# A change to a kernel

A Trainium2 kernel in Tile for eight cores. Each change is traced through the code before it is run; then its result is given, and at the end why.

## The inputs

From the reference program:

~~~python
kernel_name = 'mk_cond_seq_d2_seqx_r4_2fb039'
~~~

The reference program's inputs, by name, type and shape, before any split over the cores:

~~~text
x: bfloat16 [32, 256, 256]
cond_1024: bfloat16 [32, 256]
L0_cond_norm1_w: bfloat16 [256]
L0_cond_film1_w: bfloat16 [256, 512]
L0_cond_film1_b: bfloat16 [512]
L0_cond_q_w: bfloat16 [256, 256]
L0_cond_q_b: bfloat16 [256]
L0_cond_k_w: bfloat16 [256, 256]
L0_cond_k_b: bfloat16 [256]
L0_cond_v_w: bfloat16 [256, 256]
L0_cond_v_b: bfloat16 [256]
L0_cond_proj_w: bfloat16 [256, 256]
L0_cond_proj_b: bfloat16 [256]
L0_cond_norm2_w: bfloat16 [256]
L0_cond_film2_w: bfloat16 [256, 512]
L0_cond_film2_b: bfloat16 [512]
L0_cond_mlp_w1: bfloat16 [256, 1024]
L0_cond_mlp_b1: bfloat16 [1024]
L0_cond_mlp_w2: bfloat16 [1024, 256]
L0_cond_mlp_b2: bfloat16 [256]
L1_cond_w_ada: bfloat16 [256, 1536]
L1_cond_b_ada: bfloat16 [1536]
L1_cond_w_qkv: bfloat16 [256, 768]
L1_cond_w_proj: bfloat16 [256, 256]
L1_cond_b_proj: bfloat16 [256]
L1_cond_w_mlp1: bfloat16 [256, 1024]
L1_cond_b_mlp1: bfloat16 [1024]
L1_cond_w_mlp2: bfloat16 [1024, 256]
L1_cond_b_mlp2: bfloat16 [256]
~~~

## The kernel

This version passes the check below.

~~~python
from contextlib import ExitStack
from concourse import mybir
from concourse.libnrt import PhysicalAddress
from concourse.masks import make_identity
from concourse.replica_groups import get_dma_mask_from_physical, logical_to_physical_core_id
F32 = mybir.dt.float32
BF = mybir.dt.bfloat16
AF = mybir.ActivationFunctionType
ALU = mybir.AluOpType
AX = mybir.AxisListType
POOL = mybir.EngineType.Pool
NOSYNC = mybir.DependencyInfo(mybir.DependencyClass.NoSync, mybir.DependencyReason.DATA)
NB = 4
T = 256
EPS = 1e-6
def input_shard_spec():
    c = ("core_a", "core_b", "hbm")
    return {"x": (c, None, None), "cond_1024": (c, None)}
LAT = {"T": 190, "A": 190, "V": 150, "P": 150, "D": 0}
SAME = {"T": 0, "A": 140, "V": 100, "P": 60}
TABLE_LOAD = 1283
SCARCE = {"T": 1, "A": 1, "V": 1, "P": 0.2}
SLACK = 0.5
class Slot:
    def __init__(self, plan, kind):
        self.plan, self.kind, self.left, self.end, self.bank = plan, kind, 0, 0.0, None
    def f32(self):
        b = self.plan.psum[:, self.bank, :]
        return b
    def pair(self):
        return self.plan.psum[:, self.bank : self.bank + 2, :]
    def bf16(self):
        return self.plan.psum[:, self.bank, :].bitcast(BF)
class Op:
    __slots__ = ("opts", "fn", "deps", "users", "slot", "phase", "bonus", "prio", "lift", "gate", "start", "end", "eng", "first", "idx")
class Plan:
    KINDS = {
        "any": [(b,) for b in (4, 5, 6, 7, 0, 1, 2, 3)],
        "up": [(b,) for b in (0, 1, 2, 3)],
        "one": [(b,) for b in (4, 5, 6, 7)],
        "pair": [(0, 1), (2, 3)],
    }
    def __init__(self, psum):
        self.psum, self.ops, self.writer, self.lift = psum, [], {}, 0
    def slot(self, kind):
        return Slot(self, kind)
    def op(self, opts, fn, r=(), w=(), slot=None, phase=None, gate=None, bonus=0, after=()):
        o = Op()
        o.opts = dict(opts) if not isinstance(opts, tuple) else {opts[0]: opts[1]}
        o.fn, o.slot, o.phase, o.bonus, o.lift, o.gate = fn, slot, phase, bonus, self.lift, gate
        o.deps = []
        for k in r:
            for d in self.writer[k]:
                if d not in o.deps:
                    o.deps.append(d)
        for d in after:
            if d not in o.deps:
                o.deps.append(d)
        for k in w:
            self.writer.setdefault(k, []).append(o)
        o.users, o.start, o.end, o.eng = [], None, None, None
        o.idx = len(self.ops)
        o.first = False
        if slot is not None:
            if not slot.left:
                o.first = True
            slot.left += 1
        for d in o.deps:
            d.users.append(o)
        self.ops.append(o)
        return o
    def load(self, key, t):
        o = self.op(("D", 0), None, w=(key,))
        o.start = o.end = t
        o.eng = "D"
    def order(self):
        phases, gates, work = {}, {}, {}
        for o in self.ops:
            if o.phase is not None:
                phases[o.phase] = phases.get(o.phase, 0) + 1
                work[o.phase] = work.get(o.phase, TABLE_LOAD) + min(o.opts.values())
            if o.gate is not None:
                gates[o.gate] = gates.get(o.gate, 0) + 1
        for o in reversed(self.ops):
            c = min(o.opts.values())
            rest = max([u.prio + LAT[min(o.opts, key=o.opts.get)] for u in o.users], default=0)
            if o.phase is not None:
                rest = max(rest, sum(w for p, w in work.items() if p > o.phase))
            o.prio = c + o.bonus + rest
        holders = [None] * 8
        cur_phase = min(phases)
        free = {"T": 0.0, "A": 0.0, "V": 0.0, "P": 0.0}
        waiting = {o: sum(1 for d in o.deps if d.eng is None) for o in self.ops if o.eng is None}
        ready = [o for o, n in waiting.items() if n == 0]
        for o in self.ops:
            o.prio += o.lift
        done = []
        def slot_time(o):
            best = None
            for banks in self.KINDS[o.slot.kind]:
                t = 0.0
                for b in banks:
                    h = holders[b]
                    if h is not None:
                        if h.left:
                            t = None
                            break
                        t = max(t, h.end)
                if t is not None and (best is None or t < best[0]):
                    best = (t, banks)
            return best
        while ready:
            urgent = max(o.prio for o in ready)
            best_by_eng = {}
            for o in ready:
                if o.phase is not None and o.phase > cur_phase:
                    continue
                if o.gate is not None and any(n for g, n in gates.items() if g < o.gate):
                    continue
                sl = None
                if o.first:
                    sl = slot_time(o)
                    if sl is None:
                        continue
                ways = []
                for e, c in o.opts.items():
                    t = free[e]
                    for d in o.deps:
                        t = max(t, d.end + (LAT[d.eng] if d.eng != e else SAME[e]))
                    if sl:
                        t = max(t, sl[0] + 200)
                    ways.append((t + c, t, e, c))
                limit = min(ways)[0] + SLACK * (urgent - o.prio)
                _, t, e, c = min((x for x in ways if x[0] <= limit), key=lambda x: (SCARCE[x[2]] * x[3], x[0]))
                key = (max(t, free[e] + 40), -o.prio, o.idx)
                if e not in best_by_eng or key < best_by_eng[e][0]:
                    best_by_eng[e] = (key, o, t, c, sl)
            assert best_by_eng, "no operation can start"
            e = min(best_by_eng, key=lambda x: best_by_eng[x][2])
            _, o, t, c, sl = best_by_eng[e]
            o.start, o.end, o.eng = t, t + c, e
            free[e] = o.end
            if o.phase is not None:
                phases[o.phase] -= 1
                if not phases[o.phase]:
                    later = [p for p in phases if p > cur_phase]
                    if o.phase == cur_phase and later:
                        cur_phase = min(later)
                        sw = Op()
                        sw.start, sw.eng, sw.idx, sw.fn = free["A"], "A", o.idx, self.tables[cur_phase]
                        free["A"] += TABLE_LOAD
                        sw.end = free["A"]
                        done.append(sw)
            if o.gate is not None:
                gates[o.gate] -= 1
            if o.slot is not None:
                if o.first:
                    o.slot.bank = sl[1][0]
                    for b in sl[1]:
                        holders[b] = o.slot
                o.slot.left -= 1
                o.slot.end = max(o.slot.end, o.end)
            done.append(o)
            ready.remove(o)
            for u in o.users:
                waiting[u] -= 1
                if not waiting[u]:
                    ready.append(u)
        assert not any(waiting.values()), "operations left over"
        return sorted(done, key=lambda o: (o.start, o.idx))
    def issue(self, keep_warm):
        first = True
        for o in self.order():
            if o.eng == "T" and first:
                keep_warm(int((o.start - 500.0) / 107))
                first = False
            o.fn(o.eng)
            if self.mark is not None and o is self.mark:
                self.at_mark()
def act_cost(n, ptrs=0, sbuf=False):
    return 50 + 0.8333 * n + 93 * ptrs + (43 if sbuf else 0)
COPY32 = {"A": 477, "V": 598}
COPY16 = {"V": 331, "A": 477}
MM = 131
def kernel(tc, ins, outs):
    nc = tc.nc
    out = outs[0]
    with ExitStack() as es:
        cst = es.enter_context(tc.sbuf_pool(name="cst", bufs=1))
        act = es.enter_context(tc.sbuf_pool(name="act", bufs=1))
        wk = es.enter_context(tc.sbuf_pool(name="wk", bufs=4))
        ps = es.enter_context(tc.psum_pool(name="ps", bufs=1))
        psum = ps.tile([128, 8, 512], F32, name="psum")
        pl = Plan(psum)
        ident = cst.tile([128, 128], BF, name="ident")
        make_identity(nc, ident[:])
        xtok = [act.tile([128, 2, 256], BF, name=f"xtok{b}") for b in range(NB)]
        stA = cst.tile([14, 128], BF, name="stA")
        stC = cst.tile([6, 128], BF, name="stC")
        stB = cst.tile([40, 128], BF, name="stB")
        wt = {}
        dma = {"sp": 300.0, "act": 550.0, "pool": 1800.0, "bus": 0.0}
        def arrive(key, q, issue, nbytes):
            dma[q] += issue
            dma["bus"] = max(dma["bus"], dma[q]) + nbytes / 340.0
            pl.load(key, dma["bus"] + 950)
        def load_x(b):
            nc.sync.dma_start(out=xtok[b][:], in_=ins["x"][b].rearrange("(t p) d -> p t d", p=128))
            arrive(f"x{b}", "sp", 720, 131072)
        def load_w(key, rows, cols):
            t = cst.tile([128, rows // 128, cols], BF, name=key)
            nc.sync.dma_start(out=t[:], in_=ins[key][:, :].rearrange("(k p) n -> p k n", p=128))
            arrive(key, "sp", 720, rows * cols * 2)
            wt[key] = t
        def load_v(st, key, row, n, q):
            eng = {"sp": nc.sync, "act": nc.scalar, "pool": nc.gpsimd}[q]
            eng.dma_start(out=st[row : row + n, :], in_=ins[key][:].rearrange("(r c) -> r c", c=128))
            arrive({id(stA): "stA", id(stB): "stB", id(stC): "stC"}[id(st)], q, 720, n * 256)
        load_x(0)
        nc.scalar.dma_start(out=stA[0:8, :], in_=ins["cond_1024"][:, :].rearrange("b (f c) -> (b f) c", c=128))
        arrive("stA", "act", 720, 2048)
        load_v(stA, "L0_cond_film1_b", 10, 4, "act")
        nc.scalar.preload_act_table_set("natural_log_exp_and_others")
        load_w("L0_cond_film1_w", 256, 512)
        load_w("L0_cond_q_w", 256, 256)
        load_v(stA, "L0_cond_norm1_w", 8, 2, "sp")
        load_w("L0_cond_k_w", 256, 256)
        load_x(1)
        load_v(stC, "L0_cond_q_b", 0, 2, "pool")
        load_v(stC, "L0_cond_v_b", 2, 2, "pool")
        load_v(stC, "L0_cond_proj_b", 4, 2, "pool")
        load_x(2)
        load_x(3)
        load_w("L0_cond_v_w", 256, 256)
        load_w("L0_cond_proj_w", 256, 256)
        load_v(stB, "L0_cond_norm2_w", 0, 2, "sp")
        load_v(stB, "L0_cond_film2_b", 2, 4, "sp")
        load_w("L0_cond_film2_w", 256, 512)
        load_v(stB, "L0_cond_mlp_b1", 6, 8, "sp")
        load_v(stB, "L0_cond_mlp_b2", 14, 2, "sp")
        load_v(stB, "L1_cond_b_ada", 16, 12, "sp")
        load_v(stB, "L1_cond_b_proj", 28, 2, "sp")
        load_v(stB, "L1_cond_b_mlp1", 30, 8, "sp")
        load_v(stB, "L1_cond_b_mlp2", 38, 2, "sp")
        load_w("L0_cond_mlp_w1", 256, 1024)
        load_w("L0_cond_mlp_w2", 1024, 256)
        load_w("L1_cond_w_ada", 256, 1536)
        load_w("L1_cond_w_qkv", 256, 768)
        load_w("L1_cond_w_proj", 256, 256)
        load_w("L1_cond_w_mlp1", 256, 1024)
        load_w("L1_cond_w_mlp2", 1024, 256)
        onesm = cst.tile([128, 128], BF, name="onesm")
        nc.vector.memset(onesm[:], 1.0 / 256.0)
        heads = cst.tile([128, 8], F32, name="heads")
        nc.vector.tensor_reduce(heads[:], ident[:].rearrange("p (h c) -> p h c", c=16), axis=AX.X, op=ALU.add)
        epst = cst.tile([128, 1], F32, name="epst")
        nc.vector.memset(epst[:], EPS)
        zero = cst.tile([128, 1], F32, name="zero")
        nc.vector.memset(zero[:], 0.0)
        one = cst.tile([128, 1], F32, name="one")
        nc.vector.memset(one[:], 1.0)
        mhalf = cst.tile([128, 2], F32, name="mhalf")
        nc.vector.memset(mhalf[:], -0.5)
        vts = []
        for b in range(NB):
            vt = act.tile([128, 2, 16, 17], BF, name=f"vt{b}")
            nc.vector.memset(vt[:, :, :, 16:17], 1.0)
            vts.append(vt)
        pes = [act.tile([128, 2, 2, T], BF, name=f"pe{i}") for i in range(8)]
        ms = cst.tile([128, NB, 2], F32, name="ms")
        rs1 = cst.tile([128, NB, 2], F32, name="rs1")
        vecA = cst.tile([128, 14], F32, name="vecA")
        vecC = cst.tile([128, 6], F32, name="vecC")
        condT = cst.tile([128, NB, 2], BF, name="condT")
        vec = cst.tile([128, 40], F32, name="vec")
        qvb = cst.tile([128, 4], BF, name="qvb")
        cbias = cst.tile([128, 4], F32, name="cbias")
        sgm = cst.tile([128, 8], F32, name="sgm")
        siluT = cst.tile([128, NB, 2], BF, name="siluT")
        ada = cst.tile([128, 12, NB], F32, name="ada")
        sh1, sc1, ga1, sh2, sc2, ga2 = (ada[:, 2 * i : 2 * i + 2] for i in range(6))
        gb1 = cst.tile([128, 2, NB], F32, name="gb1")
        gb2 = cst.tile([128, 2, NB], F32, name="gb2")
        st1 = cst.tile([128, 4, NB], F32, name="st1")
        st2 = cst.tile([128, 4, NB], F32, name="st2")
        w2d = {n: cst.tile([128, 2, 256], BF, name=n) for n in ("wqT", "wkT", "wvT", "G", "Wvp")}
        def tiles(name):
            return [act.tile([128, 2, T], BF, name=f"{name}{b}") for b in range(NB)]
        xe, xo, he, ho, kT, qT, ys, zs = (tiles(n) for n in ("xe", "xo", "he", "ho", "kT", "qT", "y", "zt"))
        gs = [act.tile([128, 8, 2, T], BF, name=f"g{i}") for i in range(2)]
        land = [act.tile([128, 7, 2, 256], BF, name=f"land{b}") for b in range(NB)]
        tmp = {}
        def new(name, b, shape=(128, 2, T), dtype=BF):
            t = wk.tile(list(shape), dtype, name=name)
            tmp[name, b] = t
            return t
        def copy(e, o, i):
            if e == "A":
                nc.scalar.activation(o, i, AF.Copy)
            else:
                nc.vector.tensor_copy(o, i)
        def flat(ap):
            return ap.rearrange("p a c -> p (a c)")
        def affine(e, o, i, scale, shift):
            if e == "A":
                nc.scalar.activation(o, i, AF.Identity, bias=shift, scale=scale)
            else:
                (nc.vector if e == "V" else nc.gpsimd).tensor_scalar(o, i, scale, shift, ALU.mult, ALU.add)
        def mm(o, lhsT, rhs, start, stop, **kw):
            nc.tensor.matmul(o, lhsT, rhs, start=start, stop=stop, **kw)
        def linear_fm(s, w, col, h):
            p = s.f32()
            for m in range(2):
                for k in range(2):
                    mm(p[:, m * T : (m + 1) * T], w[:, k, col + m * 128 : col + (m + 1) * 128], h[:, k, :], k == 0, k == 1)
        def linear_tm(s, h, w):
            p = s.f32()
            for t in range(2):
                for k in range(2):
                    mm(p[:, t * 256 : (t + 1) * 256], h[:, k, t * 128 : (t + 1) * 128], w[:, k], k == 0, k == 1)
        def pe_op(cost, fn, r, w, slot=None, **kw):
            return pl.op(("T", cost), lambda e: fn(), r, w, slot, **kw)
        def transpose4(s, src, off=0):
            p = s.bf16()[:, 0:512].rearrange("p (a t) -> p a t", a=2)
            for a in range(2):
                for b in range(2):
                    nc.tensor.transpose(p[:, a, b * 128 : (b + 1) * 128], src[:, b, a * 128 : (a + 1) * 128], ident[:])
        def half16(s):
            return s.bf16()[:, 0:512].rearrange("p (a t) -> p a t", a=2)
        def half32(s):
            return s.f32().rearrange("p (a t) -> p a t", a=2)
        def norm(tag, b, x, xkeys, h, hkey, scale, shift, skeys, center, kind):
            s = pl.slot(kind)
            if center:
                def mean():
                    for k in range(2):
                        mm(s.f32()[:, 0:T], onesm[:], x[:, k, :], k == 0, k == 1)
                pe_op(2 * MM, mean, xkeys, (f"{tag}mean{b}",), s)
                def sub(e):
                    nc.vector.tensor_tensor(
                        new("xc", b)[:], x[:], s.f32()[:, 0:T].unsqueeze(1).broadcast_to([128, 2, T]), ALU.subtract
                    )
                pl.op({"V": 602}, sub, (f"{tag}mean{b}",), (f"{tag}xc{b}",), s)
                src, ck = (lambda: tmp["xc", b]), (f"{tag}xc{b}",)
            else:
                src, ck = (lambda: x), tuple(xkeys)
            def sq(e):
                a, o = src(), new("sq", b)
                if e == "A":
                    nc.scalar.activation(o[:], a[:], AF.Square)
                else:
                    (nc.vector if e == "V" else nc.gpsimd).tensor_tensor(o[:], a[:], a[:], ALU.mult)
            pl.op({"P": 1107, "V": 335, "A": 520}, sq, ck, (f"{tag}sq{b}",))
            def stat():
                for t in range(2):
                    for k in range(2):
                        mm(
                            s.f32()[:, 256 + t : 257 + t], tmp["sq", b][:, k, t * 128 : (t + 1) * 128], onesm[:, 0:1],
                            k == 0, k == 1,
                        )
            pe_op(100, stat, (f"{tag}sq{b}",), (f"{tag}st{b}",), s)
            def var(e):
                nc.vector.tensor_scalar(new("var", b, (128, 2), F32)[:], s.f32()[:, 256:258], EPS, None, ALU.add)
            pl.op({"V": 67}, var, (f"{tag}st{b}",), (f"{tag}var{b}",), s)
            def rstd(e):
                nc.gpsimd.tensor_tensor(new("rstd", b, (128, 2))[:], tmp["var", b][:], mhalf[:], ALU.pow)
            pl.op({"P": 664}, rstd, (f"{tag}var{b}",), (f"{tag}rs{b}",))
            def spread():
                for t in range(2):
                    mm(
                        s.f32()[:, t * 128 : (t + 1) * 128],
                        tmp["rstd", b][:, t : t + 1].broadcast_to([128, 128]), ident[:], True, True,
                    )
            pe_op(132, spread, (f"{tag}rs{b}",) + ck, (f"{tag}bc{b}",), s)
            pl.op(
                {"A": 263, "V": 331}, lambda e: copy(e, new("bc", b, (128, T))[:], s.f32()[:, 0:T]),
                (f"{tag}bc{b}",), (f"{tag}bs{b}",), s,
            )
            def scaled(e):
                (nc.vector if e == "V" else nc.gpsimd).tensor_tensor(
                    new("xn", b)[:], src()[:], tmp["bc", b][:].unsqueeze(1).broadcast_to([128, 2, T]), ALU.mult
                )
            pl.op({"V": 335, "P": 1107}, scaled, (f"{tag}bs{b}",) + ck, (f"{tag}xn{b}",))
            for f in range(2):
                def mod(e, f=f):
                    affine(e, h[:, f, :], tmp["xn", b][:, f, :], scale[:, f, b : b + 1], shift[:, f, b : b + 1])
                pl.op({"P": 527, "V": 256, "A": 492}, mod, (f"{tag}xn{b}",) + skeys, (hkey,))
        def columns(name, st, n, dst):
            s = pl.slot("any")
            pe_op(60, lambda: nc.tensor.transpose(s.bf16()[:, 0:n], st[:], ident[0:n, 0:n]), (name,), (name + "T",), s)
            pl.op({"V": 79}, lambda e: nc.vector.tensor_copy(dst[:], s.bf16()[:, 0:n]), (name + "T",), ("vec" + name,), s)
            return s
        def cond_linear(key, w, src, n, skey):
            s = pl.slot("any")
            def go():
                for m in range(n):
                    for k in range(2):
                        mm(
                            s.f32()[:, m * NB : (m + 1) * NB], w[:, k, m * 128 : (m + 1) * 128], src[:, :, k],
                            k == 0, k == 1,
                        )
            pe_op(50 * n, go, (key, skey), (key + "p",), s)
            return s, lambda: s.f32()[:, 0 : n * NB].rearrange("p (m b) -> p m b", b=NB)
        def film(key, bias, nw, vkey, st, okey):
            s, p = cond_linear(key, wt[key], condT, 4, "condT")
            def go(e):
                nc.vector.tensor_tensor(st[:], p(), bias.unsqueeze(2).broadcast_to([128, 4, NB]), ALU.add)
                nc.vector.scalar_tensor_tensor(
                    st[:, 0:2], st[:, 0:2], 1.0, nw.unsqueeze(2).broadcast_to([128, 2, NB]), ALU.add, ALU.mult
                )
            pl.op({"V": 290}, go, (key + "p", vkey), (okey,), s)
        sA = columns("stA", stA, 14, vecA)
        pl.op(
            {"V": 69}, lambda e: nc.vector.tensor_copy(condT[:].rearrange("p b f -> p (b f)"), sA.bf16()[:, 0:8]),
            ("stAT",), ("condT",), sA,
        )
        film("L0_cond_film1_w", vecA[:, 10:14], vecA[:, 8:10], "vecstA", st1, "st1")
        def transposed(key, name):
            s = pl.slot("any")
            pe_op(264, lambda: transpose4(s, wt[key]), (key,), (name + "p",), s)
            pl.op(COPY16, lambda e: copy(e, w2d[name][:], half16(s)), (name + "p",), (name,), s)
        def merged(a, akey, c, ckey, name, scale):
            s = pl.slot("any")
            def go():
                for i in range(2):
                    for m in range(2):
                        mm(s.f32()[:, i * 256 : (i + 1) * 256], a[:, m, i * 128 : (i + 1) * 128], c[:, m, :], m == 0, m == 1)
            pe_op(4 * MM, go, (akey, ckey), (name + "p",), s)
            def out_(e):
                if e == "A":
                    nc.scalar.activation(flat(w2d[name][:]), s.f32(), AF.Copy, scale=scale)
                else:
                    nc.vector.tensor_scalar(flat(w2d[name][:]), s.f32(), scale, None, ALU.mult)
            pl.op(COPY32, out_, (name + "p",), (name,), s)
        transposed("L0_cond_q_w", "wqT")
        transposed("L0_cond_k_w", "wkT")
        merged(w2d["wqT"], "wqT", w2d["wkT"], "wkT", "G", 1.0 / 16.0)
        transposed("L0_cond_v_w", "wvT")
        merged(w2d["wvT"], "wvT", wt["L0_cond_proj_w"], "L0_cond_proj_w", "Wvp", 1.0)
        columns("stB", stB, 40, vec)
        columns("stC", stC, 6, vecC)
        pl.op({"V": 69}, lambda e: nc.vector.tensor_copy(qvb[:], vecC[:, 0:4]), ("vecstC",), ("qvb",))
        scb = pl.slot("any")
        def cb_mm():
            for j, w in ((0, w2d["wkT"]), (2, wt["L0_cond_proj_w"])):
                for i in range(2):
                    for m in range(2):
                        mm(
                            scb.f32()[:, j + i : j + i + 1], w[:, m, i * 128 : (i + 1) * 128], qvb[:, j + m : j + m + 1],
                            m == 0, m == 1,
                        )
        pe_op(210, cb_mm, ("qvb", "wkT", "L0_cond_proj_w"), ("cbp",), scb)
        def cb_out(e):
            nc.vector.tensor_scalar(cbias[:, 0:2], scb.f32()[:, 0:2], 1.0 / 16.0, None, ALU.mult)
            nc.vector.tensor_tensor(cbias[:, 2:4], scb.f32()[:, 2:4], vecC[:, 4:6], ALU.add)
        pl.op({"V": 150}, cb_out, ("cbp", "vecstC"), ("cbias",), scb)
        film("L0_cond_film2_w", vec[:, 2:6], vec[:, 0:2], "vecstB", st2, "st2")
        pl.op({"V": 70}, lambda e: nc.vector.tensor_scalar(sgm[:], vecA[:, 0:8], -1.0, 80.0, ALU.mult, ALU.min), ("vecstA",), ("sg0",))
        pl.op({"A": 100}, lambda e: nc.scalar.activation(sgm[:], sgm[:], AF.Exp), ("sg0",), ("sg1",), phase=0)
        def silu(e):
            nc.vector.tensor_scalar(sgm[:], sgm[:], 1.0, None, ALU.add)
            nc.vector.reciprocal(sgm[:], sgm[:])
            nc.vector.tensor_tensor(siluT[:].rearrange("p b f -> p (b f)"), sgm[:], vecA[:, 0:8], ALU.mult)
        pl.op({"V": 525}, silu, ("sg1", "vecstA"), ("silu",))
        s_ada, p_ada = cond_linear("L1_cond_w_ada", wt["L1_cond_w_ada"], siluT, 12, "silu")
        def ada_out(e):
            nc.vector.tensor_tensor(ada[:], p_ada(), vec[:, 16:28].unsqueeze(2).broadcast_to([128, 12, NB]), ALU.add)
            for s in (sc1, sc2):
                nc.vector.tensor_scalar(s, s, 1.0, None, ALU.add)
            for g, o, c in ((ga1, gb1, 28), (ga2, gb2, 38)):
                nc.vector.tensor_tensor(o[:], g, vec[:, c : c + 2].unsqueeze(2).broadcast_to([128, 2, NB]), ALU.mult)
        pl.op({"V": 500}, ada_out, ("L1_cond_w_adap", "vecstB"), ("ada",), s_ada)
        def l0(b, phase, kind):
            for t in range(2):
                pl.op(
                    {"A": 400},
                    lambda e, t=t: nc.scalar.activation(
                        new("junk", (b, t), (128, 256))[:], xtok[b][:, t, :], AF.Square, accum_out=ms[:, b, t : t + 1]
                    ),
                    (f"x{b}",), (f"ms{b}",),
                )
            def rs1_out(e):
                lg = new("lg", b, (128, 2), F32)
                nc.scalar.activation(lg[:], ms[:, b], AF.Ln, bias=epst[:], scale=1.0 / 256.0)
                nc.scalar.activation(rs1[:, b], lg[:], AF.Exp, scale=-0.5)
            pl.op({"A": 425}, rs1_out, (f"ms{b}",), (f"rs1{b}",), phase=0)
            for t in range(2):
                def xnorm(e, t=t):
                    if t == 0:
                        new("xn1", b)
                    (nc.vector if e == "V" else nc.gpsimd).tensor_scalar(
                        tmp["xn1", b][:, t, :], xtok[b][:, t, :], rs1[:, b, t : t + 1], zero[:], ALU.mult, ALU.add
                    )
                pl.op(
                    {"V": 256, "P": 527}, xnorm, (f"x{b}", f"rs1{b}") + ((f"xn1{b}0",) if t else ()), (f"xn1{b}{t}", f"xn1{b}")
                )
            s = pl.slot(kind)
            pe_op(264, lambda: transpose4(s, tmp["xn1", b]), (f"xn1{b}",), (f"xnT{b}",), s)
            for f in range(2):
                pl.op(
                    {"V": 319, "A": 449},
                    lambda e, f=f: affine(
                        e, he[b][:, f, :], half16(s)[:, f, :], st1[:, f, b : b + 1], st1[:, 2 + f, b : b + 1]
                    ),
                    (f"xnT{b}", "st1"), (f"h1{b}",), s,
                )
            su = pl.slot(kind)
            pe_op(4 * MM, lambda: linear_fm(su, w2d["G"], 0, he[b]), (f"h1{b}", "G"), (f"up{b}",), su)
            def u_out(e):
                u = new("u", b)
                if e == "V":
                    nc.vector.tensor_tensor(u[:], half32(su), cbias[:, 0:2].unsqueeze(2).broadcast_to([128, 2, T]), ALU.add)
                else:
                    for f in range(2):
                        nc.scalar.activation(u[:, f, :], half32(su)[:, f, :], AF.Identity, bias=cbias[:, f : f + 1])
            pl.op({"V": 602, "A": 712}, u_out, (f"up{b}", "cbias"), (f"u{b}",), su)
            sv = pl.slot(kind)
            pe_op(4 * MM, lambda: linear_tm(sv, he[b], w2d["Wvp"]), (f"h1{b}", "Wvp"), (f"vp{b}",), sv)
            pl.op(COPY32, lambda e: copy(e, flat(new("v", b)[:]), sv.f32()), (f"vp{b}",), (f"v{b}",), sv)
            sl = pl.slot(kind)
            sp = pl.slot(kind)
            mx, sm = (cst.tile([128, 2], F32, name=f"{n}{b}") for n in ("mx", "sm"))
            for q in range(2):
                def logits(q=q):
                    for k in range(2):
                        mm(
                            sl.f32()[:, q * T : (q + 1) * T], tmp["u", b][:, k, q * 128 : (q + 1) * 128], he[b][:, k, :],
                            k == 0, k == 1,
                        )
                pe_op(2 * MM, logits, (f"u{b}", f"h1{b}"), (f"s{b}{q}",), sl)
                def top(e, q=q):
                    nc.vector.tensor_reduce(mx[:, q : q + 1], half32(sl)[:, q, :], axis=AX.X, op=ALU.max, negate=True)
                pl.op({"V": 331}, top, (f"s{b}{q}",), (f"mx{b}{q}",), sl)
                def probs(e, q=q):
                    if q == 0:
                        new("pr", b)
                    nc.scalar.activation(
                        tmp["pr", b][:, q, :], half32(sl)[:, q, :], AF.Exp, bias=mx[:, q : q + 1],
                        accum_out=sm[:, q : q + 1],
                    )
                pl.op(
                    {"A": 450}, probs, (f"mx{b}{q}",) + ((f"e{b}0",) if q else ()), (f"e{b}{q}",), sl, phase=phase
                )
                pl.op(
                    {"V": 70}, lambda e, q=q: nc.vector.reciprocal(sm[:, q : q + 1], sm[:, q : q + 1]),
                    (f"e{b}{q}",), (f"r{b}{q}",),
                )
                def normalize(e, q=q):
                    (nc.vector if e == "V" else nc.gpsimd).tensor_scalar(
                        tmp["pr", b][:, q, :], tmp["pr", b][:, q, :], sm[:, q : q + 1], zero[:], ALU.mult, ALU.add
                    )
                pl.op({"V": 256, "P": 527}, normalize, (f"r{b}{q}",), (f"pr{b}{q}",))
                def turn(q=q):
                    for k in range(2):
                        nc.tensor.transpose(
                            half16(sp)[:, k, q * 128 : (q + 1) * 128], tmp["pr", b][:, q, k * 128 : (k + 1) * 128], ident[:]
                        )
                pe_op(132, turn, (f"pr{b}{q}",) + ((f"pt{b}0",) if q else ()), (f"pt{b}{q}",), sp)
            pl.op(COPY16, lambda e: copy(e, new("pT", b)[:], half16(sp)), (f"pt{b}0", f"pt{b}1"), (f"pT{b}",), sp)
            so = pl.slot(kind)
            def x_in():
                for f in range(2):
                    for t in range(2):
                        mm(
                            half32(so)[:, f, t * 128 : (t + 1) * 128], xtok[b][:, t, f * 128 : (f + 1) * 128], ident[:],
                            f == 0 and t == 0, False, skip_group_check=True,
                        )
            xin = pe_op(264, x_in, (f"x{b}", f"pt{b}0"), (f"xi{b}",), so)
            def pv():
                for f in range(2):
                    for k in range(2):
                        mm(
                            half32(so)[:, f, :], tmp["v", b][:, k, f * 128 : (f + 1) * 128], tmp["pT", b][:, k, :],
                            False, f == 1 and k == 1, skip_group_check=True,
                        )
            pe_op(4 * MM, pv, (f"v{b}", f"pT{b}", f"xi{b}"), (f"o{b}",), so)
            for f in range(2):
                def x1_out(e, f=f):
                    bias = cbias[:, 2 + f : 3 + f]
                    if e == "A":
                        nc.scalar.activation(xo[b][:, f, :], half32(so)[:, f, :], AF.Identity, bias=bias)
                    else:
                        nc.vector.tensor_scalar(xo[b][:, f, :], half32(so)[:, f, :], bias, None, ALU.add)
                pl.op({"A": 356, "V": 392}, x1_out, (f"o{b}", "cbias"), (f"x1{b}",), so)
            norm("n", b, xo[b], (f"x1{b}",), ho[b], f"h2{b}", st2[:, 0:2], st2[:, 2:4], ("st2",), False, kind)
        def mlp(tag, bs, h, hkey, w1key, w2key, brow, func, phase):
            w1, w2, nb = wt[w1key], wt[w2key], len(bs)
            accs = [pl.slot("one") for _ in bs]
            prev = [()] * nb
            per = 2 // nb
            for j in range(8 // per):
                s = pl.slot("up")
                def up(j=j, s=s):
                    for i in range(per):
                        m = per * j + i
                        for x, b in enumerate(bs):
                            for k in range(2):
                                mm(
                                    s.f32()[:, (i + x) * T : (i + x + 1) * T], w1[:, k, m * 128 : (m + 1) * 128],
                                    h[b][:, k, :], k == 0, k == 1,
                                )
                pe_op(4 * MM, up, tuple(f"{hkey}{b}" for b in bs) + (w1key,), (f"{tag}u{bs[0]}{j}",), s, gate=phase)
                for i in range(per):
                    m = per * j + i
                    def gelu(e, i=i, m=m, s=s):
                        o = gs[bs[0] // 2][:, m, bs[0] % 2 : bs[0] % 2 + nb, :].rearrange("p b t -> p (b t)")
                        nc.scalar.activation(
                            o, s.f32()[:, i * T : (i + nb) * T], func, bias=vec[:, brow + m : brow + m + 1]
                        )
                    pl.op(
                        {"A": act_cost(nb * T, 1)}, gelu, (f"{tag}u{bs[0]}{j}", "vecstB"), (f"{tag}g{bs[0]}{j}",), s,
                        phase=phase,
                    )
                for x, b in enumerate(bs):
                    if (j + 1) * per % 2:
                        continue
                    ks = ((j + 1) * per - 2, (j + 1) * per - 1)
                    def down(ks=ks, x=x, b=b):
                        for k in ks:
                            for f in range(2):
                                mm(
                                    accs[x].f32()[:, f * T : (f + 1) * T], w2[:, k, f * 128 : (f + 1) * 128],
                                    gs[b // 2][:, k, b % 2, :], k == 0 and f == 0, k == 7 and f == 1, skip_group_check=True,
                                )
                    keys = tuple(f"{tag}g{bs[0]}{k // per}" for k in ks)
                    prev[x] = (pe_op(4 * MM, down, keys + (w2key,), (f"{tag}d{b}{ks[0]}",), accs[x], after=prev[x]),)
            return [(b, accs[x], f"{tag}d{b}6") for x, b in enumerate(bs)]
        def mlp0(bs, phase):
            for b, acc, key in mlp("a", bs, ho, "h2", "L0_cond_mlp_w1", "L0_cond_mlp_w2", 6, AF.Gelu, phase):
                for f in range(2):
                    pl.op(
                        {"V": 396},
                        lambda e, f=f, b=b, acc=acc: nc.vector.scalar_tensor_tensor(
                            xe[b][:, f, :], half32(acc)[:, f, :], vec[:, 14 + f : 15 + f], xo[b][:, f, :], ALU.add, ALU.add
                        ),
                        (key, f"x1{b}"), (f"x2{b}",), acc,
                    )
        wq = wt["L1_cond_w_qkv"]
        def pre(b):
            norm("p", b, xe[b], (f"x2{b}",), he[b], f"h3{b}", sc1, sh1, ("ada",), True, "one")
            sk = pl.slot("one")
            pe_op(4 * MM, lambda: linear_fm(sk, wq, 0, he[b]), (f"h3{b}", "L1_cond_w_qkv"), (f"kp{b}",), sk)
            pl.op(COPY32, lambda e: copy(e, flat(kT[b][:]), sk.f32()), (f"kp{b}",), (f"kT{b}",), sk)
            sq = pl.slot("one")
            pe_op(4 * MM, lambda: linear_fm(sq, wq, 256, he[b]), (f"h3{b}", "L1_cond_w_qkv"), (f"qp{b}",), sq)
            def q_out(e):
                if e == "A":
                    nc.scalar.activation(flat(qT[b][:]), sq.f32(), AF.Copy, scale=1.0 / 16.0)
                else:
                    nc.vector.tensor_scalar(flat(qT[b][:]), sq.f32(), 1.0 / 16.0, None, ALU.mult)
            pl.op(COPY32, q_out, (f"qp{b}",), (f"qT{b}",), sq)
            sv = pl.slot("one")
            pe_op(4 * MM, lambda: linear_tm(sv, he[b], wq[:, :, 512:768]), (f"h3{b}", "L1_cond_w_qkv"), (f"wp{b}",), sv)
            pl.op(
                COPY32,
                lambda e: copy(e, vts[b][:, :, :, 0:16], sv.f32().rearrange("p (t h c) -> p t h c", t=2, c=16)),
                (f"wp{b}",), (f"vt{b}",), sv,
            )
        pv_ops, score_ops = [], []
        def attn(b, phase):
            for f in range(2):
                sy = pl.slot("one")
                first = ()
                def yv(sy=sy):
                    return sy.f32()[:, 0:272].rearrange("p (q h c) -> p q h c", q=2, c=17)
                for st in range(4):
                    n = (b * 2 + f) * 4 + st
                    s = pl.slot("pair")
                    for i in range(2):
                        def mask(e, i=i, st=st, f=f):
                            t = wk.tile([128, T], BF, name="km", bufs=24)
                            tmp["km", b, f, 2 * st + i] = t
                            h = 2 * st + i
                            (nc.vector if e == "V" else nc.gpsimd).tensor_scalar(
                                t[:], kT[b][:, f, :], heads[:, h : h + 1], zero[:], ALU.mult, ALU.add
                            )
                        pl.op(
                            {"P": 527, "V": 256}, mask, (f"kT{b}",), (f"km{n}",),
                            after=(score_ops[n - 10],) if n >= 10 else (),
                        )
                    def scores(s=s, st=st, f=f):
                        for i in range(2):
                            for k in range(2):
                                mm(
                                    s.pair()[:, i, k * T : (k + 1) * T],
                                    tmp["km", b, f, 2 * st + i][:, k * 128 : (k + 1) * 128], qT[b][:, f, :], True, True,
                                )
                    score_ops.append(pe_op(4 * MM, scores, (f"km{n}", f"qT{b}"), (f"sp{n}",), s, gate=phase))
                    pl.op(
                        {"A": 904},
                        lambda e, s=s, n=n: nc.scalar.activation(
                            pes[n % 8][:].rearrange("p i k t -> p i (k t)"), s.pair(), AF.Exp
                        ),
                        (f"sp{n}",), (f"pe{n}",), s, phase=phase, after=(pv_ops[n - 8],) if n >= 8 else (),
                    )
                    def mix(st=st, n=n, yv=yv, f=f):
                        for i in range(2):
                            hl = 2 * st + i
                            for q in range(2):
                                for k in range(2):
                                    mm(
                                        yv()[:, q, hl, :], pes[n % 8][:, i, k, q * 128 : (q + 1) * 128],
                                        vts[b][:, k, 8 * f + hl, :], k == 0, k == 1,
                                    )
                    o = pe_op(210, mix, (f"pe{n}", f"vt{b}"), (f"y{b}{f}",), sy, after=first)
                    first = first or (o,)
                    pv_ops.append(o)
                def y_out(e, yv=yv, f=f):
                    rc = new("rc", (b, f), (128, 2, 8), F32)
                    nc.vector.reciprocal(rc[:], yv()[:, :, :, 16])
                    nc.vector.tensor_tensor(
                        ys[b][:, :, f * 128 : (f + 1) * 128].rearrange("p q (h c) -> p q h c", c=16), yv()[:, :, :, 0:16],
                        rc[:].unsqueeze(3).broadcast_to([128, 2, 8, 16]), ALU.mult,
                    )
                pl.op({"V": 500}, y_out, (f"y{b}{f}",), (f"yn{b}{f}",), sy)
        def gated(tag, b, s, key, x, xkey, gate, gb, o, okey):
            for f in range(2):
                def base(e, f=f):
                    if e == "V":
                        nc.vector.tensor_scalar(o[:, f, :], x[:, f, :], gb[:, f, b : b + 1], None, ALU.add)
                    else:
                        nc.gpsimd.tensor_scalar(o[:, f, :], x[:, f, :], one[:], gb[:, f, b : b + 1], ALU.mult, ALU.add)
                pl.op({"P": 527, "V": 196}, base, (xkey, "ada"), (f"{tag}xb{b}{f}",))
                pl.op(
                    {"V": 396},
                    lambda e, f=f: nc.vector.scalar_tensor_tensor(
                        o[:, f, :], half32(s)[:, f, :], gate[:, f, b : b + 1], o[:, f, :], ALU.mult, ALU.add
                    ),
                    (key, f"{tag}xb{b}{f}"), (okey,), s,
                )
        def post(b):
            so = pl.slot("one")
            prev = ()
            for f in range(2):
                s = pl.slot("one")
                def tr(f=f, s=s):
                    for q in range(2):
                        nc.tensor.transpose(
                            s.bf16()[:, q * 128 : (q + 1) * 128], ys[b][:, q, f * 128 : (f + 1) * 128], ident[:]
                        )
                pe_op(132, tr, (f"yn{b}{f}",), (f"yp{b}{f}",), s)
                pl.op(
                    {"V": 198, "A": 263}, lambda e, f=f, s=s: copy(e, new("yT", (b, f), (128, T))[:], s.bf16()[:, 0:T]),
                    (f"yp{b}{f}",), (f"yT{b}{f}",), s,
                )
                def proj(f=f):
                    for m in range(2):
                        mm(
                            so.f32()[:, m * T : (m + 1) * T], wt["L1_cond_w_proj"][:, f, m * 128 : (m + 1) * 128],
                            tmp["yT", (b, f)][:], f == 0 and m == 0, f == 1 and m == 1, skip_group_check=True,
                        )
                prev = (pe_op(2 * MM, proj, (f"yT{b}{f}", "L1_cond_w_proj"), (f"pj{b}{f}",), so, after=prev),)
            gated("c", b, so, f"pj{b}1", xe[b], f"x2{b}", ga1, gb1, xo[b], f"x3{b}")
            norm("q", b, xo[b], (f"x3{b}",), ho[b], f"h4{b}", sc2, sh2, ("ada",), True, "one")
        def mlp1(bs, phase):
            for b, acc, key in mlp("b", bs, ho, "h4", "L1_cond_w_mlp1", "L1_cond_w_mlp2", 30, AF.Gelu_apprx_tanh, phase):
                gated("z", b, acc, key, xo[b], f"x3{b}", ga2, gb2, xe[b], f"z{b}")
                s = pl.slot("one")
                pe_op(264, lambda b=b, s=s: transpose4(s, xe[b]), (f"z{b}",), (f"zp{b}",), s)
                pl.op(COPY16, lambda e, b=b, s=s: copy(e, zs[b][:], half16(s)), (f"zp{b}",), (f"zs{b}",), s, bonus=8500 if b > 1 else 0)
        odst = out[:, :, :].rearrange("(r b) (t p) d -> b p r t d", b=NB, p=128)
        def send(bs):
            for arm in tc.SwitchCoreId([POOL, mybir.EngineType.SP], n=128):
                rank = arm.logical % 8
                node = arm.node_id_4
                dst = logical_to_physical_core_id(arm.logical - rank, node)
                if rank:
                    to = PhysicalAddress.from_phys(dst, node_id=node)
                    mask = get_dma_mask_from_physical(arm.pa.phys, dst)
                    for b in bs:
                        cc.remote_dma(
                            land[b][:, rank - 1], zs[b][:], remote_sem=cc.sems[b], pid=to.pnc, routing_id=to.rid,
                            dma_engine_mask=mask,
                        )
                else:
                    total = 0
                    for r in range(1, 8):
                        src = logical_to_physical_core_id(arm.logical + r, node)
                        total += bin(get_dma_mask_from_physical(src, dst)).count("1")
                    if 0 in bs:
                        cc.wait_entry_barrier(synchronizes=[l[:] for l in land])
                    for b in bs:
                        nc.sync.dma_start(out=odst[b][:, 0], in_=zs[b][:])
                        cc.wait_inc(cc.sems[b], total, acquire=[land[b][:]])
                        for t in range(2):
                            nc.sync.dma_start(out=odst[b][:, 1:8, t], in_=land[b][:, :, t])
        for b in range(NB):
            l0(b, 0, "any")
        mlp0((0, 1), 1)
        mlp0((2, 3), 1)
        for b in range(NB):
            pre(b)
            attn(b, 2)
            post(b)
        mlp1((0, 1), 3)
        flag = cst.tile([1, 1], mybir.dt.int32, name="flag")
        nc.vector.memset(flag[:], 0)
        def at_mark():
            reg = nc.values_load(flag[0:1, 0:1], engines=(mybir.EngineType.PE, mybir.EngineType.Activation, mybir.EngineType.DVE, POOL, mybir.EngineType.SP), min_val=0, max_val=100000)
            with tc.If(reg > 0, preferred_fallthrough_block=False):
                nc.vector.tensor_copy(zs[0][:], xe[0][:])
                nc.scalar.activation(zs[1][:], xe[1][:], AF.Copy)
                nc.tensor.matmul(psum[:, 7, 384:512], onesm[:], onesm[:], start=True, stop=True)
        pl.at_mark = at_mark
        pl.mark = pl.writer["zs1"][0]
        pl.op({"P": 4000}, lambda e: send((0, 1)), ("zs0", "zs1"), ("send",), bonus=8000)
        mlp1((2,), 3)
        mlp1((3,), 3)
        pl.tables = [
            lambda e, n=n: nc.scalar.preload_act_table_set(n)
            for n in (None, "gelu_and_others", "exp_and_others", "gelu_apprx_tanh_and_others")
        ]
        with tc.collective(replica_groups=[list(range(8))], sems=NB, shared_outs=[l[:] for l in land]) as cc:
            with tc.manual_schedule():
                def keep_warm(n):
                    for _ in range(n):
                        mm(psum[:, 7, 384:512], onesm[:], onesm[:], True, True)
                pl.issue(keep_warm)
                send((2, 3))
~~~

## The check

Each version is built for the chip and then run in the instruction-level simulator with its race detector on. The run must end, and the outputs must be finite and agree with the reference within bounds. A version can fail by a data race, a semaphore race, a deadlock, NaN or inf, wrong values, a read of memory that it has not written, or a refusal by the build. The simulator fills memory that was never written with NaN and refuses most reads of bytes that still belong to an earlier tile. Tile gives a tile its slot at its first write; tiles of one tag take their slots in the order in which the code first writes them, while other ready work may be reordered; a deadlock over slots is found when the kernel is built.

## Change 1, to the kernel above

~~~diff
--- before.py
+++ after.py
@@ -42,6 +42,7 @@
     }
     def __init__(self, psum):
         self.psum, self.ops, self.writer, self.lift = psum, [], {}, 0
+        self.mark = None
     def slot(self, kind):
         return Slot(self, kind)
     def op(self, opts, fn, r=(), w=(), slot=None, phase=None, gate=None, bonus=0, after=()):
@@ -175,7 +176,7 @@
                 keep_warm(int((o.start - 500.0) / 107))
                 first = False
             o.fn(o.eng)
-            if self.mark is not None and o is self.mark:
+            if o is self.mark:
                 self.at_mark()
 def act_cost(n, ptrs=0, sbuf=False):
     return 50 + 0.8333 * n + 93 * ptrs + (43 if sbuf else 0)
@@ -189,6 +190,7 @@
         cst = es.enter_context(tc.sbuf_pool(name="cst", bufs=1))
         act = es.enter_context(tc.sbuf_pool(name="act", bufs=1))
         wk = es.enter_context(tc.sbuf_pool(name="wk", bufs=4))
+        wk2 = es.enter_context(tc.sbuf_pool(name="wk2", bufs=1))
         ps = es.enter_context(tc.psum_pool(name="ps", bufs=1))
         psum = ps.tile([128, 8, 512], F32, name="psum")
         pl = Plan(psum)
@@ -287,6 +289,15 @@
         def tiles(name):
             return [act.tile([128, 2, T], BF, name=f"{name}{b}") for b in range(NB)]
         xe, xo, he, ho, kT, qT, ys, zs = (tiles(n) for n in ("xe", "xo", "he", "ho", "kT", "qT", "y", "zt"))
+        zf = tiles("zf")
+        recip = cst.tile([128, NB, 2, 2, 8], F32, name="recip")
+        clip = cst.tile([128, 128], F32, name="clip")
+        count = cst.tile([128, 1], BF, name="count")
+        onec = cst.tile([128, 1], BF, name="onec")
+        nc.vector.memset(onec[:], 1.0)
+        bad = cst.tile([1, 1], mybir.dt.int32, name="bad")
+        safe = [cst.tile([128, n], d, name=k) for k, n, d in (("skm", T, BF), ("sp", T, BF), ("spT", T, BF), ("smx", 1, F32), ("ssm", 1, F32))]
+        safe[2] = safe[2][:].rearrange("p (k t) -> p k t", k=2)
         gs = [act.tile([128, 8, 2, T], BF, name=f"g{i}") for i in range(2)]
         land = [act.tile([128, 7, 2, 256], BF, name=f"land{b}") for b in range(NB)]
         tmp = {}
@@ -706,11 +717,11 @@
                     first = first or (o,)
                     pv_ops.append(o)
                 def y_out(e, yv=yv, f=f):
-                    rc = new("rc", (b, f), (128, 2, 8), F32)
-                    nc.vector.reciprocal(rc[:], yv()[:, :, :, 16])
+                    rc = recip[:, b, f]
+                    nc.vector.reciprocal(rc, yv()[:, :, :, 16])
                     nc.vector.tensor_tensor(
                         ys[b][:, :, f * 128 : (f + 1) * 128].rearrange("p q (h c) -> p q h c", c=16), yv()[:, :, :, 0:16],
-                        rc[:].unsqueeze(3).broadcast_to([128, 2, 8, 16]), ALU.mult,
+                        rc.unsqueeze(3).broadcast_to([128, 2, 8, 16]), ALU.mult,
                     )
                 pl.op({"V": 500}, y_out, (f"y{b}{f}",), (f"yn{b}{f}",), sy)
         def gated(tag, b, s, key, x, xkey, gate, gb, o, okey):
@@ -754,10 +765,56 @@
             norm("q", b, xo[b], (f"x3{b}",), ho[b], f"h4{b}", sc2, sh2, ("ada",), True, "one")
         def mlp1(bs, phase):
             for b, acc, key in mlp("b", bs, ho, "h4", "L1_cond_w_mlp1", "L1_cond_w_mlp2", 30, AF.Gelu_apprx_tanh, phase):
-                gated("z", b, acc, key, xo[b], f"x3{b}", ga2, gb2, xe[b], f"z{b}")
+                gated("z", b, acc, key, xo[b], f"x3{b}", ga2, gb2, zf[b], f"z{b}")
                 s = pl.slot("one")
-                pe_op(264, lambda b=b, s=s: transpose4(s, xe[b]), (f"z{b}",), (f"zp{b}",), s)
+                pe_op(264, lambda b=b, s=s: transpose4(s, zf[b]), (f"z{b}",), (f"zp{b}",), s)
                 pl.op(COPY16, lambda e, b=b, s=s: copy(e, zs[b][:], half16(s)), (f"zp{b}",), (f"zs{b}",), s, bonus=8500 if b > 1 else 0)
+        def check():
+            r = recip[:].rearrange("p b f q h -> p (b f q h)")
+            def outside(e):
+                nc.vector.tensor_scalar(clip[:], r, 1e-30, 1e30, ALU.max, ALU.min)
+                nc.vector.tensor_tensor(clip[:], clip[:], r, ALU.not_equal)
+                nc.vector.tensor_reduce(count[:], clip[:], axis=AX.X, op=ALU.max)
+            pl.op({"V": 700}, outside, tuple(f"yn{b}{f}" for b in range(NB) for f in range(2)), ("count",))
+            s = pl.slot("one")
+            pe_op(50, lambda: mm(s.f32()[0:1, 0:1], count[:], onec[:], True, True), ("count",), ("badp",), s)
+            pl.op({"V": 70}, lambda e: nc.vector.tensor_copy(bad[:], s.f32()[0:1, 0:1]), ("badp",), ("bad",), s)
+        def safe_attn(b):
+            km, p, pT, mx, sm = safe
+            for f in range(2):
+                for hl in range(8):
+                    nc.gpsimd.tensor_scalar(km[:], kT[b][:, f, :], heads[:, hl : hl + 1], zero[:], ALU.mult, ALU.add)
+                    for q in range(2):
+                        sl = psum[:, 2 * q, 0:T]
+                        mm(sl, qT[b][:, f, q * 128 : (q + 1) * 128], km[:], True, True)
+                        nc.vector.tensor_reduce(mx[:], sl, axis=AX.X, op=ALU.max, negate=True)
+                        nc.scalar.activation(p[:], sl, AF.Exp, bias=mx[:], accum_out=sm[:])
+                        nc.vector.reciprocal(sm[:], sm[:])
+                        nc.vector.tensor_scalar(p[:], p[:], sm[:], None, ALU.mult)
+                        turned = psum[:, 2 * q + 1, 0:128].bitcast(BF).rearrange("p (k t) -> p k t", k=2)
+                        for k in range(2):
+                            nc.tensor.transpose(turned[:, k, :], p[:, k * 128 : (k + 1) * 128], ident[:])
+                        nc.vector.tensor_copy(pT, turned)
+                        y = psum[:, 4 + q, 0:16]
+                        for k in range(2):
+                            mm(y, pT[:, k, :], vts[b][:, k, 8 * f + hl, 0:16], k == 0, k == 1)
+                        c = f * 128 + hl * 16
+                        nc.vector.tensor_copy(ys[b][:, q, c : c + 16], y)
+        def safe_l1(bs):
+            nonlocal pl, wk
+            fast, fast_wk = pl, wk
+            nc.scalar.preload_act_table_set("exp_and_others")
+            for b in bs:
+                safe_attn(b)
+            nc.scalar.preload_act_table_set("gelu_apprx_tanh_and_others")
+            pl, wk = Plan(psum), wk2
+            for b in bs:
+                for key in (f"x2{b}", f"yn{b}0", f"yn{b}1", "ada", "vecstB") + tuple(k for k in wt if k.startswith("L1")):
+                    pl.load(key, 0.0)
+                post(b)
+                mlp1((b,), 3)
+            pl.issue(lambda n: None)
+            pl, wk = fast, fast_wk
         odst = out[:, :, :].rearrange("(r b) (t p) d -> b p r t d", b=NB, p=128)
         def send(bs):
             for arm in tc.SwitchCoreId([POOL, mybir.EngineType.SP], n=128):
@@ -792,17 +849,15 @@
             pre(b)
             attn(b, 2)
             post(b)
+        check()
         mlp1((0, 1), 3)
-        flag = cst.tile([1, 1], mybir.dt.int32, name="flag")
-        nc.vector.memset(flag[:], 0)
+        rv = []
         def at_mark():
-            reg = nc.values_load(flag[0:1, 0:1], engines=(mybir.EngineType.PE, mybir.EngineType.Activation, mybir.EngineType.DVE, POOL, mybir.EngineType.SP), min_val=0, max_val=100000)
-            with tc.If(reg > 0, preferred_fallthrough_block=False):
-                nc.vector.tensor_copy(zs[0][:], xe[0][:])
-                nc.scalar.activation(zs[1][:], xe[1][:], AF.Copy)
-                nc.tensor.matmul(psum[:, 7, 384:512], onesm[:], onesm[:], start=True, stop=True)
-        pl.at_mark = at_mark
-        pl.mark = pl.writer["zs1"][0]
+            engines = [getattr(mybir.EngineType, n) for n in ("PE", "Activation", "DVE", "Pool", "SP")]
+            rv.append(nc.values_load(bad[0:1, 0:1], engines=engines, min_val=0, max_val=128))
+            with tc.If(rv[0] > 0, preferred_fallthrough_block=False):
+                safe_l1((0, 1))
+        pl.at_mark, pl.mark = at_mark, pl.writer["zs1"][0]
         pl.op({"P": 4000}, lambda e: send((0, 1)), ("zs0", "zs1"), ("send",), bonus=8000)
         mlp1((2,), 3)
         mlp1((3,), 3)
@@ -816,4 +871,6 @@
                     for _ in range(n):
                         mm(psum[:, 7, 384:512], onesm[:], onesm[:], True, True)
                 pl.issue(keep_warm)
+                with tc.If(rv[0] > 0, preferred_fallthrough_block=False):
+                    safe_l1((2, 3))
                 send((2, 3))
~~~

### Trace

**Step 1. Hunks in order.**
- `Plan.__init__` sets `self.mark = None`, and `issue` drops the None test.
- A new pool `wk2` has `bufs=1`.
- New tiles: `zf` (4 × 1 KiB), `recip`, `clip`, `count`, `onec`, `bad`, five `safe` tiles.
- `y_out` writes `recip[:, b, f]` in place of the pool tile `rc`.
- `mlp1` ends in `zf[b]` in place of `xe[b]`.
- `check()` adds three plan ops and one "one" slot.
- `safe_attn` uses PSUM banks 0 to 5 directly.
- `safe_l1` rebinds `pl` and `wk`, plans `post` and `mlp1` for a pair of batches, and issues them.
- `at_mark` loads `bad` and opens an If around `safe_l1((0, 1))`. A second If around `safe_l1((2, 3))` precedes the last send.

**Step 2. Do the rebinding and the nested plan work in Python?** `nonlocal pl, wk` names two locals of `kernel`, and `new` reads `wk` when called, so the nested issue allocates in `wk2`. The inner plan has no `tables`. That list is read only when a later phase exists, and every phased op has `phase=3`, so `later` is empty. No `o` is None, so `o is self.mark` stays false there. All outside keys of `post` and `mlp1` are loaded: x2, yn, ada, vecstB, the L1 weights. Loading `ada` twice appends a second "D" op, which is harmless. Four "one" banks suffice: the four `tr` slots free at their copies. No assertion fires here.

**Step 3. `recip` and `check`.** Is every element of `recip` written before `outside`? `y_out` writes [128,2,8] for each of four b and two f, and `outside` reads all eight `yn` keys. The rearrange gives 4·2·2·8 = 128 columns, matching `clip`. `count` is [128,1] BF; the matmul output is psum[0:1, 0:1], K = 128, M = 1. A count of 0 or 1 per partition sums to at most 128, within `max_val=128`. The Vector engine reads PSUM and writes int32 in SBUF, which is legal.

**Step 4. Is `bad` emitted before `at_mark`?** No key ties the `zs1` op to `bad`. `outside` becomes ready when attention ends, while the marked op follows sixteen gelus of about 570 ns each in phase 3. The greedy loop picks per engine by earliest start, so a low-priority 700 ns Vector op still enters any gap. `bad` very likely precedes the mark, though no printed dependency forces it.

**Step 5. `zf` in place of `xe`.** `gated("z", ...)` writes both halves in `base`, then adds in place; `transpose4` reads under key `z{b}`. `xe` then keeps x2 for the safe path, which writes `xo` again from `xe`. This closes on `base`'s line.

**Step 6. Space, in bytes per partition.** 
- Act: xtok 4096, vt 4352, pes 16384, eight tile families 32768, zf 4096, gs 16384, land 28672. Together 106752.
- Weights 34816 and merged weights 5120: 146688.
- wk: km 12288, eight 1 KiB names × 4 = 32768, junk, bc and yT 6144: 197888.
- wk2: xc, sq, xn 3072, bc and yT 1024: 201984.
- Small constants with recip, clip and the safe tiles come to about 5 KB: roughly 207000.

The Trainium skill's SBUF page gives 208 KiB usable, 212992 bytes. It fits.

**Step 7. `safe_attn` operands.** `turned` is 128 fp32 words bitcast to 256 bf16, shaped 2 × 128, matching `pT`. `sl` has q on partitions and keys on columns. Banks 2q, 2q+1 and 4+q stay within 0 to 5. The branch is entered only for a bad reciprocal. In the first If these banks may hold partial work of batches 2 and 3, but with ordinary data it is not run. It is still built.

**Step 8. How do two batches share the one-slot tags of `wk2`?** `safe_l1` adds both b of the pair to one `Plan` and calls `pl.issue` once, so emission is sorted by start time across both. Names repeat over b: `yT`, `xc`, `sq`, `var`, `rstd`, `bc`, `xn`. Each has one slot.

First trips: the four `tr` ops are ready at 0, and each slot adds 200. T runs `tr` for (0,0) at 200 to 332, (1,0) at 332 to 464, (0,1) to 596, (1,1) to 728. The (0,0) copy starts at 332 + 190 = 522. The (1,0) copy is ready at 654. `proj` (0,0) cannot start before 522 + 198 + 150 = 870. Thus the second `yT` is first written in the code before the first one's reader. Alone this need not close a cycle: the reader is on TensorE, which does not stand behind that copy.

**Step 9. Does `xc` close one?** `sub` exists only on V (602). `xc0` is read by `sq` and much later by `scaled`, after stat, `var`, `rstd`, spread and the bc copy. `var` is also V only. `sub(0)` ending at S puts `var(0)` no sooner than about S + 100 + 335 + 150 + 100 + 190, near S + 875. Batch 1 lags by only a couple of 396 ns `gated` ops and its `mean`, so `sub(1)` starts around S, before `var(0)`.

V's emitted order is therefore `sub(0)`, `sub(1)`, ..., `var(0)`. `sub(1)` is the first write of `xc1` and needs the slot of `xc0`. That slot is free only after `scaled(0)`. `scaled(0)` needs `bc0`, which needs `rstd0`, which needs `var(0)`, and that stands behind `sub(1)` on the same queue. The Trainium skill's PSUM page calls the VectorE queue strict FIFO. The cycle does not depend on whether `scaled(0)` takes V or Pool.

**Step 10. Can the builder reorder out of it?** The issue lies in `with tc.manual_schedule():`, which keeps the emitted order. If it did not apply inside the If, V could run `var(0)` first. Those lines are not printed. The main plan avoids this with `bufs=4` for four batches. The untaken branch gives no relief, since slots are assigned while building.

**Step 11. Weighing.** Python names, operands and space close. Emission of `bad` before its load is likely but unforced. The one-slot `wk2` under a two-batch interleaved plan is met first, at build, in the first If. Forecast: a slot deadlock at build, with some doubt about ordering inside the If.

Verdict before the run: it deadlocks (chance of passing: 23 in 100).

### Result

The version deadlocked.

~~~text
concourse.bass_interp.DeadlockException: Deadlock detected!
Tile xc_2645 (needed by I-2646, InstTensorTensor from kernel.py::351) is waiting for a slot of tag 'xc' (without tag= or offset=, a tile's tag is its name) of pool 'wk2' (bufs=1); all of that tag's slots are held by xc_2640.
If the tiles on a line above must be live at the same time, raise bufs= for their tag or give some of them another tag.
Core 0, ins I-2651, InstTensorTensor from kernel.py::363 deadlocked waiting for instruction I-2646, InstTensorTensor from kernel.py::351 to complete in instruction I-2651
Core 0, ins I-2657, InstTensorScalarPtr from kernel.py::374 deadlocked waiting for instruction I-2651, InstTensorTensor from kernel.py::363 to start in instruction I-2657
Core 0, ins I-2658, InstMatmult from kernel.py::321 deadlocked waiting for instruction I-2646, InstTensorTensor from kernel.py::351 to complete in instruction I-2658
Core 0, ins I-2658, InstMatmult from kernel.py::321 deadlocked waiting for instruction I-2651, InstTensorTensor from kernel.py::363 to complete in instruction I-2658
Core 0, ins I-2659, InstMatmult from kernel.py::321 deadlocked waiting for instruction I-2646, InstTensorTensor from kernel.py::351 to complete in instruction I-2659
Core 0, ins I-2659, InstMatmult from kernel.py::321 deadlocked waiting for instruction I-2651, InstTensorTensor from kernel.py::363 to complete in instruction I-2659
Core 0, ins I-2659, InstMatmult from kernel.py::321 deadlocked waiting for instruction I-2658, InstMatmult from kernel.py::321 to start in instruction I-2659
Core 0, ins I-2660, InstMatmult from kernel.py::321 de
~~~

## Trying a fix

Step 9 found this: `xc_2645`, wanted by I-2646 (`sub`), waits for `xc_2640` in `wk2` (bufs=1), and Vector's queue holds `var` I-2657 behind I-2651. A repair must issue one batch's plan before planning the next; this keeps `wk2` at one slot and adds no space.

~~~diff
--- before.py
+++ after.py
@@ -808,11 +808,12 @@
                 safe_attn(b)
             nc.scalar.preload_act_table_set("gelu_apprx_tanh_and_others")
-            pl, wk = Plan(psum), wk2
+            wk = wk2
             for b in bs:
+                pl = Plan(psum)
                 for key in (f"x2{b}", f"yn{b}0", f"yn{b}1", "ada", "vecstB") + tuple(k for k in wt if k.startswith("L1")):
                     pl.load(key, 0.0)
                 post(b)
                 mlp1((b,), 3)
-            pl.issue(lambda n: None)
+                pl.issue(lambda n: None)
             pl, wk = fast, fast_wk
         odst = out[:, :, :].rearrange("(r b) (t p) d -> b p r t d", b=NB, p=128)
~~~

Each plan now writes `xc`, `sq`, `var`, `rstd`, `bc` and `xn` once, and all readers are emitted before the next batch. Only `yT` comes twice: its second copy waits for the first `proj`, which TensorE reaches without that copy. Space is unchanged. Open risks are the unforced order of `bad` before its load, and the never-entered arm in the middle of accumulation groups. Both weigh less than the closed cycle. Chance of passing: 73 in 100.

The patched version read memory that it had not written, or went out of bounds.

~~~text
concourse.bass_interp.WorkerFailure: Worker process crashed during simulation: 1 (exit code 1), 2 (exit code 1), 3 (exit code 1), 4 (exit code 1), 5 (exit code 1), 6 (exit code 1), 7 (exit code 1), 8 (exit code 1)
Worker 1 raised RuntimeError: Attempt to read data for sbuf tensor bad_256 (id: 105) accessed memory that's uninitialized
(The other workers' errors are in this exception's `raised`, and on stderr.)
~~~

### A second try, on top of the first

The slot deadlock no longer shows; the run gets further and meets a fault it hid. Worker 1 reports a read of `bad_256` while uninitialized. `at_mark` reads `bad[0:1, 0:1]` in `values_load` right after the marked `zs1` op, but that op's only key is `zp1`. No operation reads `bad`, so `outside`, `badp` and the copy carry almost no priority, and `badp` also needs a "one" bank and TensorE among the phase-3 matmuls. Likely the plan therefore puts the copy after the mark: the order that step 4 called unforced. A repair must make the marked op depend on `bad`. A read key does this and hands its priority to the three ops. The nested plan reuses `mlp1`, so `safe_l1` must load the key too.

~~~diff
--- before.py
+++ after.py
@@ -769,5 +769,8 @@
                 s = pl.slot("one")
                 pe_op(264, lambda b=b, s=s: transpose4(s, zf[b]), (f"z{b}",), (f"zp{b}",), s)
-                pl.op(COPY16, lambda e, b=b, s=s: copy(e, zs[b][:], half16(s)), (f"zp{b}",), (f"zs{b}",), s, bonus=8500 if b > 1 else 0)
+                pl.op(
+                    COPY16, lambda e, b=b, s=s: copy(e, zs[b][:], half16(s)),
+                    (f"zp{b}",) + (("bad",) if b == 1 else ()), (f"zs{b}",), s, bonus=8500 if b > 1 else 0,
+                )
         def check():
             r = recip[:].rearrange("p b f q h -> p (b f q h)")
@@ -811,5 +814,5 @@
             for b in bs:
                 pl = Plan(psum)
-                for key in (f"x2{b}", f"yn{b}0", f"yn{b}1", "ada", "vecstB") + tuple(k for k in wt if k.startswith("L1")):
+                for key in (f"x2{b}", f"yn{b}0", f"yn{b}1", "ada", "vecstB", "bad") + tuple(k for k in wt if k.startswith("L1")):
                     pl.load(key, 0.0)
                 post(b)
~~~

The marked op can now start only after the copy into `bad` has ended, so the sorted emission puts the write before the load. Nothing that leads to `bad` depends on `zs1`, and accumulator slots drain without it, so planning should not stall. The new priorities shift the main plan's order, which is a small risk for the slots of `wk`. A fault in the arms or around the second If may still be hidden. Chance of passing: 76 in 100.

The patched version passed the check.

The run confirms that, with `bad` tied to `zs1`, the build ends and the load reads a written value; it was not run on a chip. No run tests the key in `safe_l1` alone. The patch cures the fault and gives up some freedom in placing `zs1`. "No operation reads `bad`" holds for planned operations only: `values_load` reads it. Both tries say "must" of one repair among several: more slots, if they fit, could also have opened the first cycle, and a later place for the load would also do for the second fault. The runs do not show that either safe arm was entered, so the pass says nothing of what the arms compute. `zs0` still has no key before the mark, so its fast copy could overwrite a recomputed `zs[0]`.

## Why change 1 failed

The deciding rule comes from the code and the first message: a one-slot tag cannot serve two chains if the second chain's allocation is emitted, on an in-order queue, ahead of work that the first needs to release its slot. In the main plan the same `norm` lines use `wk` with `bufs=4` for four batches.

The second rule comes from `order()` and the second run: a callback fired after a planned operation is sure to come only after that operation, what it depends on, directly or through others, and what the phases and gates put ahead of these. If another planned operation, one that no phase or gate puts ahead, writes an input of the callback, such a dependency is what guarantees the write before the read; without it the order is left to the planned times. Before the change `at_mark` read `flag`, which was set by a memset ahead of the whole plan, so any mark was late enough.

On a chip. The build stops while the instructions are being ordered, so no program exists and nothing reaches a chip.

The trace in hindsight. Step 9 decided the first fault, and its sum of 875 recounts correctly.

Step 4 is false in "sixteen gelus of about 570 ns each". For `mlp1((0, 1), 3)`, `per = 2 // nb` is 1, giving eight gelus of about 570 ns. Its "very likely precedes the mark" did not hold either: the first try's run read `bad` unwritten, and the run passed once the patched version added the key. What did hold is its remark that no printed dependency forces the order.

The first result settles Step 10's doubt, which rested on unprinted builder lines: no reordering rescued the build. Step 11's "first If" is likely, as the message names no If.

To carry over. When a helper planned for several batches is re-issued from a pool with fewer slots than batches, check whether one scheduling pass interleaves the batches. If so, follow each tag from its first write to its last reader and look for the next batch's allocation standing earlier on the same queue. When a callback hangs on a planned operation, check that this operation depends, directly or through others, on every planned write that the callback reads; a gap in the schedule is no guarantee.
